# A change to a kernel

A Trainium2 kernel in raw Bass. Each change is traced through the code before it is run; then its result is given, and at the end why.

## The inputs

From the reference program:

~~~python
kernel_name = 'mk_decoder_postln_d1_seqx_r4_4f60dd'
~~~

The reference program's inputs, by name, type and shape:

~~~text
x: float32 [4, 512, 256]
ctx_1024: float32 [4, 512, 256]
L0_attn_q_w: float32 [256, 256]
L0_attn_k_w: float32 [256, 256]
L0_attn_v_w: float32 [256, 256]
L0_attn_b_w: float32 [4, 256]
L0_attn_convq_w: float32 [256, 4]
L0_attn_convk_w: float32 [256, 4]
L0_attn_convv_w: float32 [256, 4]
L0_attn_fir_s: float32 [4, 64, 3]
L0_attn_fir_l: float32 [4, 64, 31]
L0_attn_fir_wd: float32 [4, 64, 64]
L0_attn_g1_w: float32 [512, 316]
L0_attn_g1_b: float32 [512]
L0_attn_g2_w: float32 [20, 512]
L0_attn_g2_b: float32 [20]
L0_attn_value_bias: float32 [4]
L0_attn_log_temp: float32 [4]
L0_attn_floor_logit: float32 [4]
L0_attn_onorm_w: float32 [64]
L0_attn_o_w: float32 [256, 256]
L0_xattn_Wq: float32 [256, 256]
L0_xattn_bq: float32 [256]
L0_xattn_Wk: float32 [256, 256]
L0_xattn_bk: float32 [256]
L0_xattn_Wv: float32 [256, 256]
L0_xattn_bv: float32 [256]
L0_xattn_Wo: float32 [256, 256]
L0_xattn_bo: float32 [256]
L0_ffn_w_gate: int32 [768, 256]
L0_ffn_w_up: int32 [768, 256]
L0_ffn_w_down: int32 [256, 768]
~~~

## The kernel

This version passes the check below. Parts that the changes do not touch are left out, as marked.

~~~python
from contextlib import ExitStack
import numpy as np
import concourse.bass as bass
from concourse import mybir
F32 = mybir.dt.float32
I32 = mybir.dt.int32
ALU = mybir.AluOpType
ACT = mybir.ActivationFunctionType
AX = mybir.AxisListType
P = 128
B, L, D = 4, 512, 256
H, DK = 4, 64
KT = D // P
TT = L // P
BT = B * TT
# ... lines 16 to 22 left out
XH, XD = 16, 16
# ... lines 24 to 28 left out
def shape_constants():
# ... lines 30 to 55 left out
    dft[:, 1, 0] = (-1.0) ** t
    inv[0, 0], inv[0, 1] = 1.0 / L, (-1.0) ** t / L
    c["dft"] = dft.reshape(2, P, 4 * P).transpose(1, 0, 2).reshape(P, -1)
    c["idft"] = inv.reshape(P, -1)
    z = np.ones((P, 2, XH)); z[0, 0] = 0.0
    c["not_dc"] = z.reshape(P, -1)
    c["is_dc"] = (1.0 - z).reshape(P, -1)
    row = np.zeros((P, P)); row[0, 0] = L
# ... lines 64 to 73 stand in the diff
        n = int(np.prod(shape))
        v = arena[:, at:at + n]
        if len(shape) == 2:
            v = v.rearrange("p (a b) -> p a b", a=shape[0])
        elif len(shape) == 3:
            v = v.rearrange("p (a b c) -> p a b c", a=shape[0], b=shape[1])
        elif len(shape) == 4:
# ... lines 81 to 89 left out
def layer_norm(dve, scratch, b, x, buf, sig, summed, dst, done):
    v = dve
    for t in range(TT):
        dve.wait_ge(sig[summed].sem, sig[summed].at(b, t // 2 + 1))
        v.bn_stats(buf["ln"][:, t, :], x[:, t, :]).then_inc(sig["ln_st"].sem, 1)
    dve.wait_ge(sig["ln_st"].sem, sig["ln_st"].at(b, TT))
    v.memset(scratch, 0.0)
    for t in range(TT):
        v.bn_aggr(buf["mv"][:, t, :], buf["ln"][:, t, :]).then_inc(sig["ln_st"].sem, 1)
    dve.wait_ge(sig["ln_st"].sem, sig["ln_st"].at(b, 2 * TT))
    v.tensor_scalar(buf["ve"], buf["mv"][:, :, 1], 1e-5, None, ALU.add).then_inc(sig["ln_st"].sem, 1)
    dve.wait_ge(sig["ln_rs"].sem, sig["ln_rs"].at(b, 1))
    for t in range(TT):
        v.tensor_scalar(dst(t), x[:, t, :], buf["mv"][:, t, 0:1], buf["rs"][:, t:t + 1], ALU.subtract,
                        ALU.mult).then_inc(sig[done].sem, 1)
def layer(nc, dr, out):
    ctx = ExitStack()
# ... lines 107 to 114 stand in the diff
        delta = sb("delta", [P, BT, D])
        arena = sb("arena", [P, 22800])
        v_tiles = v_win[:, :, :].rearrange("p (t two) c -> p t two c", two=2)
        const_shapes = {n: a.shape[1] for n, a in shape_constants().items()}
        const = {n: sb("c_" + n, [P, w]) for n, w in const_shapes.items()}
        ident = const["ident"]
        levels = const["levels"][:, :].rearrange("p (k c) -> p k c", k=LEVELS - 1)
# ... lines 122 to 147 left out
        half_exp = sb("half_exp", [P, 2, 16])
        loaded = Signal(ctx.enter_context(nc.semaphore("loaded")), 0)
        ready = Signal(ctx.enter_context(nc.semaphore("ready")), 0)
        scratch = sb("scratch", [P, 1])[:]
        n_loads = [0]
        A1 = carve(arena, {
            "xT": (KT, L), "acc": (2, L), "qT": (KT, L), "kT": (KT, L), "vT": (KT, DK + L), "sq": (4, L),
# ... lines 155 to 172 stand in the diff
                load(qkv_w[:], dr["qkv_wT"].rearrange("(k p) n -> p k n", p=P))
                load(beta_w[:], dr["b_wT"].rearrange("(k p) n -> p k n", p=P))
                load(conv_w[:], dr["conv_w"].rearrange("(m p) j -> p m j", p=P))
                load(short_w[:], dr["fir_s"].rearrange("(k p) j -> p k j", p=P))
                for n in const:
                    load(const[n][:], dr["c_" + n])
                load(g1x_w[:], dr["g1x_wT"].rearrange("(k p) n -> p k n", p=P))
                sp.wait_ge(s1["pads"].sem, 5)
# ... lines 181 to 195 left out
                with sp.Fori(0, B) as b:
                    sp.wait_ge(s1["beta_mm"].sem, s1["beta_mm"].at(b, 0))
                    sp.dma_start(A1["xT"], dr["xT"][b].rearrange("(k p) t -> p k t", p=P)).then_inc(s1["xT_in"].sem, 16)
            @block.tensor
            def _(pe):
                mm = nc.tensor.matmul
                pe.wait_ge(loaded.sem, 16 * n_loads[0])
                pe.wait_ge(s1["pads"].sem, 5)
                with pe.Fori(0, B) as b:
                    pe.wait_ge(s1["xT_in"].sem, s1["xT_in"].at(b, 16))
                    for m in range(6):
                        pe.wait_ge(s1["conv"].sem, s1["conv"].at(b, 3 * (m - 2) if m >= 3 else 0))
# ... lines 208 to 211 left out
                    pe.wait_ge(s1["ss_eps"].sem, s1["ss_eps"].at(b, 0))
                    pe.wait_ge(s1["beta_th"].sem, s1["beta_th"].at(b, 0))
# ... lines 214 to 217 left out
                    i.then_inc(s1["beta_mm"].sem, 1)
                    pe.wait_ge(s1["squares"].sem, s1["squares"].at(b, 4))
                    pe.wait_ge(s1["beta_th"].sem, s1["beta_th"].at(b, 1))
# ... lines 221 to 226 left out
                    pe.wait_ge(s1["silu"].sem, s1["silu"].at(b, 6))
                    pe.wait_ge(s1["o_out"].sem, s1["o_out"].at(b, 0))
                    pe.wait_ge(s1["u_out"].sem, s1["u_out"].at(b, 0))
                    pe.wait_ge(s1["s_out"].sem, s1["s_out"].at(b, 0))
# ... lines 231 to 245 left out
                    for t in range(TT):
# ... lines 247 to 255 left out
                        pe.wait_ge(s1["conv"].sem, s1["conv"].at(b, 18))
# ... lines 257 to 280 left out
                    def turn_x(k, t):
# ... lines 282 to 292 left out
                        for h in range(H):
                            i = nc.tensor.transpose(bank[6 + t % 2][:, h * P:(h + 1) * P], A1["X"][:, t, h, :], ident[:])
# ... lines 295 to 297 left out
                    for k in range(1, LEVELS):
                        for t in range(TT):
# ... lines 300 to 305 left out
                            for h in range(H):
                                i = mm(bank[t % 2][:, h * DK:(h + 1) * DK], A1["ALT"][:, t, h, :],
                                       A1["X"][:, t, h, :].rearrange("p (g two s) -> p g two s", two=2, s=1 << k)[:, :, 0, :],
# ... lines 309 to 323 left out
                    for t in range(TT):
                        tok = slice(t * P, (t + 1) * P)
                        if t:
                            pe.wait_ge(s1["s_out"].sem, s1["s_out"].at(b, t))
# ... lines 328 to 334 left out
                            pe.wait_ge(s1["u_out"].sem, s1["u_out"].at(b, t))
# ... lines 336 to 343 left out
                        i.then_inc(s1["u_mm"].sem, 1)
                        pe.wait_ge(s1["u_out"].sem, s1["u_out"].at(b, t + 1))
                        if t < TT - 1:
# ... lines 347 to 350 left out
                            i.then_inc(s1["s_mm"].sem, 1)
                        if t >= 2:
                            pe.wait_ge(s1["o_out"].sem, s1["o_out"].at(b, t - 1))
# ... lines 354 to 363 left out
                        i.then_inc(s1["o_mm"].sem, 1)
            @block.scalar
            def _(act):
                a = nc.scalar.activation
                act.wait_ge(loaded.sem, 16 * n_loads[0])
                act.wait_ge(s1["pads"].sem, 5)
                a(inv_temp[:], gate_par[:, 1, :], ACT.Exp, scale=-1.0).then_inc(ready.sem, 1)
                a(floor[:], gate_par[:, 2, :], ACT.Tanh, scale=0.5).then_inc(ready.sem, 1)
                with act.Fori(0, B) as b:
                    def silu(m):
                        act.wait_ge(s1["conv"].sem, s1["conv"].at(b, 3 * m + 3))
                        dst = [A1["qT"], A1["kT"]][m // 2][:, m % 2, :] if m < 4 else A1["vT"][:, m - 4, DK:]
                        a(dst, A1["acc"][:, m % 2, :], ACT.Silu).then_inc(s1["silu"].sem, 1)
                    for m in range(6):
                        act.wait_ge(s1["proj"].sem, s1["proj"].at(b, m + 1))
                        act.wait_ge(s1["silu"].sem, s1["silu"].at(b, m - 1 if m >= 2 else 0))
                        a(A1["acc"][:, m % 2, :], bank[m % 3][:], ACT.Copy,
                          scale=conv_w[:, m, CONV_K - 1:CONV_K]).then_inc(s1["tap_last"].sem, 1)
                        if m:
                            silu(m - 1)
                    silu(5)
                    act.wait_ge(s1["beta_mm"].sem, s1["beta_mm"].at(b, 1))
                    a(A1["th"], bank[3][:, 0:16], ACT.Tanh, scale=0.5).then_inc(s1["beta_th"].sem, 1)
                    for m in range(4):
                        act.wait_ge(s1["silu"].sem, s1["silu"].at(b, m + 1))
# ... lines 389 to 412 left out
                    for t in range(TT):
                        act.wait_ge(s1["u_mm"].sem, s1["u_mm"].at(b, t + 1))
                        nc.scalar.copy(A1["U"], bank[4][:, 0:D]).then_inc(s1["u_out"].sem, 1)
            @block.vector
            def _(dve):
                v = nc.vector
                v.memset(g1s_w[32:64, :], 0.0).then_inc(s1["pads"].sem, 1)
                dve.wait_ge(loaded.sem, 16 * n_loads[0])
                dve.wait_ge(s1["pads"].sem, 5)
                dve.wait_ge(ready.sem, 2)
                v.tensor_copy(inv_temp5[:], over_last(inv_temp[:], NG)).then_inc(ready.sem, 1)
                v.tensor_scalar(floor[:], floor[:], 0.5, 0.5, ALU.mult, ALU.add).then_inc(ready.sem, 1)
                dve.wait_ge(ready.sem, 4)
                v.tensor_scalar(keep[:], floor[:], -4.0, 1.0, ALU.mult, ALU.add).then_inc(ready.sem, 1)
                g2b = g2_bias[:].rearrange("p (h g) -> p h g", g=NG)
                v.tensor_tensor(g2b[:, :, NG - 1], g2b[:, :, NG - 1], gate_par[:, 0, :], ALU.add).then_inc(ready.sem, 1)
                with dve.Fori(0, B) as b:
                    for m in range(6):
                        for j in range(1, CONV_K):
                            if j == 1:
                                dve.wait_ge(s1["tap_last"].sem, s1["tap_last"].at(b, m + 1))
                            else:
                                dve.wait_ge(s1["conv"].sem, s1["conv"].at(b, 3 * m + j - 1))
                            acc = A1["acc"][:, m % 2, j:L]
                            v.scalar_tensor_tensor(out=acc, in0=bank[m % 3][:, 0:L - j],
                                                   scalar=conv_w[:, m, CONV_K - 1 - j:CONV_K - j], in1=acc,
                                                   op0=ALU.mult, op1=ALU.add).then_inc(s1["conv"].sem, 1)
                    dve.wait_ge(s1["ssq_mm"].sem, s1["ssq_mm"].at(b, 1))
                    dve.wait_ge(s1["beta_th"].sem, s1["beta_th"].at(b, 1))
                    v.tensor_scalar(A1["ss"], bank[3][:, 16:48], 1e-6, None, ALU.add).then_inc(s1["ss_eps"].sem, 1)
                    v.tensor_scalar(A1["th"], A1["th"], 0.5, 0.5, ALU.mult, ALU.add).then_inc(s1["c_steps"].sem, 1)
                    dve.wait_ge(s1["ss_eps"].sem, s1["ss_eps"].at(b, 1))
# ... lines 445 to 459 left out
                    dve.wait_ge(s1["silu"].sem, s1["silu"].at(b, 6))
                    for k in range(KT):
                        for j in range(FIR_S):
# ... lines 463 to 468 left out
                            v.scalar_tensor_tensor(out=A1["sh"][:, k, :], in0=src, scalar=w, in1=A1["sh"][:, k, :],
                                                   op0=ALU.mult, op1=ALU.add).then_inc(s1["sh_conv"].sem, 1)
# ... lines 471 to 475 left out
                    for k in range(1, LEVELS):
# ... lines 477 to 481 left out
                        for t in range(TT):
                            n = TT * (k - 1) + t
                            dve.wait_ge(s1["w_mm"].sem, s1["w_mm"].at(b, n + 1))
                            x = evens(A1["X"][:, t, :, :], k)
# ... lines 486 to 491 left out
                    for t in range(TT):
# ... lines 493 to 496 left out
                        if t < TT - 1:
                            dve.wait_ge(s1["s_mm"].sem, s1["s_mm"].at(b, t + 1))
                            v.tensor_tensor(A1["S"][:, (t + 1) % 2, :, :], bank[5][:, 0:D].rearrange("p (k c) -> p k c", k=KT),
                                            over_tiles(const["blocks"][:], KT), ALU.mult).then_inc(s1["s_out"].sem, 1)
                        dve.wait_ge(s1["o_mm"].sem, s1["o_mm"].at(b, t + 1))
                        v.tensor_tensor(delta[:, b * TT + t, :].rearrange("p (h c) -> p h c", h=H),
                                        bank[6 + t % 2][:, 0:D].rearrange("p (h c) -> p h c", h=H),
                                        over_last(A1["rn"][:, 0, t, :], DK), ALU.mult).then_inc(s1["o_out"].sem, 1)
            @block.gpsimd
            def _(pool):
                g = nc.gpsimd
                g.memset(half_exp[:, 0, :], -0.5).then_inc(s1["pads"].sem, 1)
                g.memset(A1["vT"][:, 0, 0:DK], 0.0).then_inc(s1["pads"].sem, 1)
                g.memset(A1["vT"][:, 1, 0:DK], 0.0).then_inc(s1["pads"].sem, 1)
                g.memset(half_exp[:, 1, :], 0.5).then_inc(s1["pads"].sem, 1)
                pool.wait_ge(s1["pads"].sem, 5)
                pool.wait_ge(loaded.sem, 16 * n_loads[0])
                with pool.Fori(0, B) as b:
                    pool.wait_ge(s1["ss_eps"].sem, s1["ss_eps"].at(b, 1))
                    g.tensor_tensor(A1["rn"].rearrange("p a t h -> p (a t h)"), A1["ss"],
                                    half_exp[:, :, :].rearrange("p a n -> p (a n)"), ALU.pow).then_inc(s1["norms"].sem, 1)
                    for t in range(TT):
                        pool.wait_ge(s1["a_scaled"].sem, s1["a_scaled"].at(b, H * (t + 1)))
                        g.tensor_tensor(A1["X"][:, t, :, :], A1["AL"][:, t, :, :], over_tiles(const["level0"][:], H),
                                        ALU.mult).then_inc(s1["x_first"].sem, 1)
                        pool.wait_ge(s1["x_first"].sem, s1["x_first"].at(b, 2 * t + 1))
                        g.tensor_tensor(A1["X"][:, t, :, :], A1["X"][:, t, :, :], over_tiles(ident[:], H),
                                        ALU.add).then_inc(s1["x_first"].sem, 1)
# ... lines 525 to 535 stand in the diff
                        for f in range(2):
                            src = dr[("toep_w", "toep_l")[f]][i * 2 + h]
                            src = bass.AP(src.tensor, src.offset, [[PIECE, P], [1, DK * PIECE]])
                            sp.dma_start(toep[h][:, f * DK:(f + 1) * DK, :].rearrange("p f c -> p (f c)"), src)\
                                .then_inc(toep_in[h].sem, 16)
            @block.tensor
            def _(pe):
                with pe.Fori(0, NPIECE // 2) as i:
                    for h in range(2):
                        pe.wait_ge(toep_in[h].sem, toep_in[h].at(i, 32))
                        pe.wait_ge(s2["fir_out"].sem, s2["fir_out"].at(i, h - 1 if h else 0))
                        for c in range(PIECE):
                            mm = nc.tensor.matmul(bank[h][:, c * B * NJ:(c + 1) * B * NJ], toep[h][:, :, c],
                                                  v_win[:, :, i * (2 * PIECE) + h * PIECE + c],
                                                  start=True, stop=True)
                        mm.then_inc(s2["fir_mm"].sem, 1)
            @block.vector
            def _(dve):
                with dve.Fori(0, NPIECE // 2) as i:
                    for h in range(2):
                        dve.wait_ge(s2["fir_mm"].sem, s2["fir_mm"].at(i, h + 1))
                        nc.vector.tensor_copy(wl[:, :, bass.ds(i * (2 * PIECE) + h * PIECE, PIECE)],
                                              bank[h][:].rearrange("p (c j) -> p j c", c=PIECE))\
                            .then_inc(s2["fir_out"].sem, 1)
        A3 = carve(arena, {
            "xT": (KT, L), "x": (TT, D), "st": (TT * 3, 3, H), "tw": (NJ, 3, H), "sw": (NJ, 24), "statT": (L,),
            "hdnT": (GH // P, L), "lg": (TT, H, NG), "mx": (TT, H), "w": (TT, H, NG), "wsel": (2, TT, H),
# ... lines 563 to 573 stand in the diff
            elif n == 3:
                src = v_tiles[:, bass.ds(b * TT, TT), 1, :]
            else:
                src = [short, delta][n - 1][:, bass.ds(b * TT, TT), :]
            return src.rearrange("p t (h c) -> p t h c", h=H)
        def stat(n, s):
            if n == 0:
                return A3["tw"][:, :, s, :]
            return A3["st"].rearrange("p (t r) s h -> p t r s h", r=3)[:, :, n - 1, s, :]
# ... lines 583 to 588 stand in the diff
                    sp.wait_ge(s3["res"].sem, s3["res"].at(b, 0))
                    sp.dma_start(A3["x"], dr["x"][b].rearrange("(t p) d -> p t d", p=P)).then_inc(s3["x3_in"].sem, 16)
            @block.tensor
            def _(pe):
                mm = nc.tensor.matmul
                pe.wait_ge(s3["zeros3"].sem, 2)
                with pe.Fori(0, B) as b:
                    pe.wait_ge(s3["sw_out"].sem, s3["sw_out"].at(b, 2))
                    pe.wait_ge(s3["roots"].sem, s3["roots"].at(b, 2))
                    pe.wait_ge(s3["oT_out"].sem, s3["oT_out"].at(b, 0))
# ... lines 599 to 601 left out
                    i.then_inc(s3["st_turned"].sem, 1)
# ... lines 603 to 605 left out
                    i.then_inc(s3["st_turned"].sem, 1)
                    pe.wait_ge(s3["st_out"].sem, s3["st_out"].at(b, 2))
                    pe.wait_ge(s3["x3_in"].sem, s3["x3_in"].at(b, 32))
                    pe.wait_ge(s3["res"].sem, s3["res"].at(b, 0))
                    for m in range(GH // P):
# ... lines 611 to 615 left out
                        mm(bank[2 + m % 2][:], g1s_w[0:88, m * P:(m + 1) * P], A3["statT"][0:88, :],
                           start=False, stop=True).then_inc(s3["hdn_mm"].sem, 1)
                    pe.wait_ge(s3["gelu"].sem, s3["gelu"].at(b, GH // P))
                    pe.wait_ge(s3["lg_steps"].sem, s3["lg_steps"].at(b, 0))
# ... lines 620 to 624 left out
                    pe.wait_ge(s3["lg_steps"].sem, s3["lg_steps"].at(b, 9))
                    pe.wait_ge(s3["w_sel"].sem, s3["w_sel"].at(b, 0))
# ... lines 627 to 632 left out
                    pe.wait_ge(s3["o_norm"].sem, s3["o_norm"].at(b, 0))
# ... lines 634 to 640 left out
                    pe.wait_ge(s3["o_norm"].sem, s3["o_norm"].at(b, 2))
# ... lines 642 to 645 left out
                    pe.wait_ge(s3["oT_out"].sem, s3["oT_out"].at(b, 2))
                    for t in range(TT):
                        for k in range(KT):
                            i = mm(bank[2 + t // 2][:, (t % 2) * D:(t % 2 + 1) * D], onT[:, k, t * P:(t + 1) * P],
                                   ow_w[:, k, :], start=(k == 0), stop=(k == KT - 1))
                        if t % 2:
                            i.then_inc(s3["y_mm"].sem, 1)
            @block.scalar
            def _(act):
                a = nc.scalar.activation
                act.wait_ge(s3["zeros3"].sem, 2)
                with act.Fori(0, B) as b:
                    for n in range(4):
                        act.wait_ge(s3["red"].sem, s3["red"].at(b, 3 * (n - 1) if n >= 2 else 0))
                        T = NJ if n == 0 else TT
                        a(A3["sqb"][:, n % 2, 0:T * D].rearrange("p (t h c) -> p t h c", t=T, h=H), branch(n, b),
                          ACT.Square).then_inc(s3["sq_out"].sem, 1)
                    act.wait_ge(s3["small"].sem, s3["small"].at(b, 4))
                    a(A3["tw"][:, :, 1, :], A3["tw"][:, :, 1, :], ACT.Sqrt).then_inc(s3["roots"].sem, 1)
                    a(A3["st"][:, :, 1, :], A3["st"][:, :, 1, :], ACT.Sqrt).then_inc(s3["roots"].sem, 1)
                    act.wait_ge(s3["st_turned"].sem, s3["st_turned"].at(b, 1))
                    nc.scalar.copy(A3["statT"][64:88, :], bank[1][64:88, :]).then_inc(s3["st_out"].sem, 1)
                    act.wait_ge(s3["st_turned"].sem, s3["st_turned"].at(b, 2))
                    nc.scalar.copy(A3["statT"][0:36, :], bank[0][0:36, :]).then_inc(s3["st_out"].sem, 1)
                    for m in range(GH // P):
                        act.wait_ge(s3["hdn_mm"].sem, s3["hdn_mm"].at(b, m + 1))
                        a(A3["hdnT"][:, m, :], bank[2 + m % 2][:], ACT.Gelu, bias=g1_bias[:, m:m + 1])\
                            .then_inc(s3["gelu"].sem, 1)
                    act.wait_ge(s3["lg_steps"].sem, s3["lg_steps"].at(b, 4))
# ... lines 675 to 678 left out
                    for k in range(KT):
                        act.wait_ge(s3["o_turned"].sem, s3["o_turned"].at(b, k + 1))
                        a(onT[:, k, :], bank[k][:], ACT.Copy, scale=onorm[:, 0:1]).then_inc(s3["oT_out"].sem, 1)
            @block.vector
            def _(dve):
                v = nc.vector
                dve.wait_ge(s3["zeros3"].sem, 2)
                with dve.Fori(0, B) as b:
                    for n in range(4):
                        T = NJ if n == 0 else TT
                        v.tensor_reduce(stat(n, 0), branch(n, b), AX.X, ALU.add).then_inc(s3["red"].sem, 1)
                        v.tensor_reduce(stat(n, 2), branch(n, b), AX.X, ALU.max,
                                        apply_absolute_value=True).then_inc(s3["red"].sem, 1)
                        dve.wait_ge(s3["sq_out"].sem, s3["sq_out"].at(b, n + 1))
                        v.tensor_reduce(stat(n, 1), A3["sqb"][:, n % 2, 0:T * D].rearrange("p (t h c) -> p t h c", t=T, h=H),
                                        AX.X, ALU.add).then_inc(s3["red"].sem, 1)
                    dve.wait_ge(s3["red"].sem, s3["red"].at(b, 12))
                    for s in (A3["tw"], A3["st"]):
                        v.tensor_scalar(s[:, :, 0, :], s[:, :, 0, :], 1.0 / DK, None, ALU.mult).then_inc(s3["small"].sem, 1)
                        v.tensor_scalar(s[:, :, 1, :], s[:, :, 1, :], 1.0 / DK, 1e-8, ALU.mult, ALU.max)\
                            .then_inc(s3["small"].sem, 1)
                    dve.wait_ge(s3["roots"].sem, s3["roots"].at(b, 1))
                    dve.wait_ge(s3["small"].sem, s3["small"].at(b, 4))
                    tw = A3["tw"].rearrange("p j s h -> p j (s h)")
                    v.tensor_copy(A3["sw"][0:DK, :, 0:12], tw[0:DK, :, :]).then_inc(s3["sw_out"].sem, 1)
                    v.tensor_copy(A3["sw"][DK:P, :, 12:24], tw[DK:P, :, :]).then_inc(s3["sw_out"].sem, 1)
                    lg, w = A3["lg"], A3["w"]
# ... lines 706 to 709 left out
                    v.tensor_tensor(flat(lg), bank[4][:, 0:80].rearrange("p (t n) -> p t n", t=TT),
                                    over_tiles(g2_bias[:], TT), ALU.add).then_inc(s3["lg_steps"].sem, 1)
                    dve.wait_ge(s3["lg_steps"].sem, s3["lg_steps"].at(b, 1))
                    v.tensor_tensor(flat(lg), flat(lg), over_tiles(inv_temp5[:, :, :].rearrange("p h g -> p (h g)"), TT),
                                    ALU.mult).then_inc(s3["lg_steps"].sem, 1)
                    dve.wait_ge(s3["lg_steps"].sem, s3["lg_steps"].at(b, 2))
                    v.tensor_reduce(mx, groups(lg), AX.X, ALU.max).then_inc(s3["lg_steps"].sem, 1)
                    dve.wait_ge(s3["lg_steps"].sem, s3["lg_steps"].at(b, 3))
                    v.tensor_tensor(groups(lg), groups(lg), over_last(mx, NG), ALU.subtract).then_inc(s3["lg_steps"].sem, 1)
                    dve.wait_ge(s3["lg_exp"].sem, s3["lg_exp"].at(b, 1))
                    v.tensor_reduce(mx, groups(lg), AX.X, ALU.add).then_inc(s3["lg_steps"].sem, 1)
                    dve.wait_ge(s3["lg_steps"].sem, s3["lg_steps"].at(b, 5))
                    v.reciprocal(mx, mx).then_inc(s3["lg_steps"].sem, 1)
                    dve.wait_ge(s3["lg_steps"].sem, s3["lg_steps"].at(b, 6))
                    v.tensor_tensor(A3["mx"], A3["mx"], over_tiles(keep[:], TT), ALU.mult).then_inc(s3["lg_steps"].sem, 1)
                    dve.wait_ge(s3["lg_steps"].sem, s3["lg_steps"].at(b, 7))
                    v.tensor_tensor(groups(w), groups(lg), over_last(mx, NG), ALU.mult).then_inc(s3["lg_steps"].sem, 1)
                    dve.wait_ge(s3["lg_steps"].sem, s3["lg_steps"].at(b, 8))
                    w4 = w[:, :, :, 0:NG - 1]
                    v.tensor_tensor(w4, w4, over_tiles(over_last(floor[:], NG - 1), TT), ALU.add)\
                        .then_inc(s3["lg_steps"].sem, 1)
                    dve.wait_ge(s3["lg_steps"].sem, s3["lg_steps"].at(b, 9))
# ... lines 732 to 736 left out
                    v.tensor_copy(ws[0:DK], tw2[0:DK, :, :, 2]).then_inc(s3["w_sel"].sem, 1)
                    v.tensor_copy(ws[DK:P], tw2[DK:P, :, :, 1]).then_inc(s3["w_sel"].sem, 1)
                    dve.wait_ge(s3["w_sel"].sem, s3["w_sel"].at(b, 2))
# ... lines 740 to 743 left out
                    for i2 in range(2):
                        dve.wait_ge(s3["mix_sq"].sem, s3["mix_sq"].at(b, i2 + 1))
                        v.tensor_reduce(A3["ssh"][:, i2 * 8:i2 * 8 + 8],
                                        A3["sqb"][:, i2, 0:2 * D].rearrange("p (g c) -> p g c", c=DK), AX.X, ALU.add)\
                            .then_inc(s3["mix_ss"].sem, 1)
                    dve.wait_ge(s3["mix_ss"].sem, s3["mix_ss"].at(b, 2))
                    v.tensor_scalar(A3["ssh"], A3["ssh"], 1.0 / DK, 1e-5, ALU.mult, ALU.add).then_inc(s3["mix_ss"].sem, 1)
                    dve.wait_ge(s3["r_head"].sem, s3["r_head"].at(b, 1))
                    for i2 in range(2):
                        v.tensor_tensor(on[:, 2 * i2:2 * i2 + 2, :].rearrange("p t (h c) -> p (t h) c", h=H),
                                        bank[6 + i2][:].rearrange("p (g c) -> p g c", c=DK),
                                        over_last(A3["rh"][:, i2 * 8:i2 * 8 + 8], DK), ALU.mult).then_inc(s3["o_norm"].sem, 1)
                    for i2 in range(2):
                        dve.wait_ge(s3["y_mm"].sem, s3["y_mm"].at(b, i2 + 1))
                        v.tensor_tensor(xr[:, 2 * i2:2 * i2 + 2, :], A3["x"][:, 2 * i2:2 * i2 + 2, :],
                                        bank[2 + i2][:].rearrange("p (t c) -> p t c", t=2), ALU.add).then_inc(s3["res"].sem, 1)
                    layer_norm(dve, scratch, b, xr, A3, s3, "res", lambda t: delta[:, b * TT + t, :], "x1_out")
            @block.gpsimd
            def _(pool):
                g = nc.gpsimd
                g.memset(A3["sw"], 0.0).then_inc(s3["zeros3"].sem, 1)
                g.memset(A3["statT"], 0.0).then_inc(s3["zeros3"].sem, 1)
                with pool.Fori(0, B) as b:
                    pool.wait_ge(s3["lg_steps"].sem, s3["lg_steps"].at(b, 9))
# ... lines 768 to 774 left out
                    g.tensor_tensor(ps, ps, pd, ALU.add).then_inc(s3["p_sum"].sem, 1)
                    pool.wait_ge(s3["p_sum"].sem, s3["p_sum"].at(b, 3))
                    pool.wait_ge(s3["p_v"].sem, s3["p_v"].at(b, 1))
                    g.tensor_tensor(ps, ps, A3["pv"], ALU.add).then_inc(s3["p_sum"].sem, 1)
                    pool.wait_ge(s3["mix_ss"].sem, s3["mix_ss"].at(b, 3))
                    g.tensor_tensor(A3["rh"], A3["ssh"], half_exp[:, 0, :], ALU.pow).then_inc(s3["r_head"].sem, 1)
                    pool.wait_ge(s3["ln_st"].sem, s3["ln_st"].at(b, 9))
                    g.tensor_tensor(A3["rs"], A3["ve"], half_exp[:, 0, 0:TT], ALU.pow).then_inc(s3["ln_rs"].sem, 1)
        A4 = carve(arena, {
            "xeo": (2, 2, D), "ctx": (TT, D), "ceo": (2, 2, D), "XFT": (KT, 512), "CFT": (KT, 512), "QF": (4, D),
            "KVF": (4, 2 * D), "PR": (4, 2, D), "RD": (4, 2, XH), "CC": (2, 2, XH), "t1": (2, XH), "t2": (2, XH),
            "t3": (2, XH), "t4": (2, XH), "Es": (HALF,), "co": (L + 2,), "m8": (8,), "mr": (8,), "nb": (1,),
# ... lines 787 to 802 stand in the diff
            @block.tensor
            def _(pe):
                mm = nc.tensor.matmul
                pe.wait_ge(s4["sentinels"].sem, 2)
                with pe.Fori(0, B) as b:
                    for src, go, done, first, free in ((A4["ceo"], "ceo", "cf_mm", 2, "at4_out"), (A4["xeo"], "xeo", "xf_mm", 0, "res4")):
                        pe.wait_ge(s4[go].sem, s4[go].at(b, 2))
                        pe.wait_ge(s4[free].sem, s4[free].at(b, 0))
                        pe.wait_ge(s4["es_out"].sem, s4["es_out"].at(b, 0))
                        pe.wait_ge(s4["co_out"].sem, s4["co_out"].at(b, 0))
# ... lines 813 to 819 left out
                    pe.wait_ge(s4["af"].sem, s4["af"].at(b, 0))
                    pe.wait_ge(s4["ot_out"].sem, s4["ot_out"].at(b, 0))
# ... lines 822 to 831 left out
                    pe.wait_ge(s4["res4"].sem, s4["res4"].at(b, 0))
# ... lines 833 to 851 left out
                    pe.wait_ge(s4["at4_out"].sem, s4["at4_out"].at(b, 1))
# ... lines 853 to 866 left out
                    pe.wait_ge(s4["ot_out"].sem, s4["ot_out"].at(b, 4))
# ... lines 868 to 874 left out
            def _(act):
                a = nc.scalar.activation
                act.wait_ge(s4["sentinels"].sem, 2)
                with act.Fori(0, B) as b:
                    for d in range(KT):
                        act.wait_ge(s4["cf_mm"].sem, s4["cf_mm"].at(b, d + 1))
# ... lines 881 to 892 left out
                    nc.scalar.copy(A4["Es"][0:XH, :], bank[2][0:XH, 0:HALF]).then_inc(s4["es_out"].sem, 1)
# ... lines 894 to 906 left out
            def _(dve):
                v = nc.vector
                dve.wait_ge(s4["sentinels"].sem, 2)
                with dve.Fori(0, B) as b:
                    x1 = delta[:, bass.ds(b * TT, TT), :]
                    dve.wait_ge(s4["x2_out"].sem, s4["x2_out"].at(b, 0))
                    v.tensor_tensor(A4["xeo"][:, 0, :, :], x1[:, 0:2, :], x1[:, 2:4, :], ALU.add).then_inc(s4["xeo"].sem, 1)
# ... lines 914 to 920 left out
                    v.tensor_reduce(A4["RD"].rearrange("p a e h -> p (a e h)"),
                                    A4["PR"].rearrange("p a e (h c) -> p (a e h) c", c=XD), AX.X, ALU.add)\
# ... lines 923 to 925 left out
                    steps = [(A4["t1"], rd(1), not_dc, ALU.mult), (A4["t2"], rd(2), rd(3), ALU.subtract),
                             (A4["t4"], rd(1), is_dc, ALU.mult), (A4["CC"][:, 0, :, :], rd(0), A4["t1"], ALU.add),
                             (A4["t3"], A4["t2"], not_dc, ALU.mult), (A4["CC"][:, 1, :, :], A4["t3"], A4["t4"], ALU.add)]
# ... lines 929 to 933 left out
                    dve.wait_ge(s4["es_out"].sem, s4["es_out"].at(b, 1))
                    es, od = A4["Es"][0:XH, :], bank[2][0:XH, HALF:L]
                    v.tensor_tensor(A4["co"][0:XH, 0:HALF], es, od, ALU.add).then_inc(s4["co_out"].sem, 1)
                    v.tensor_tensor(A4["co"][0:XH, HALF:L], es, od, ALU.subtract).then_inc(s4["co_out"].sem, 1)
                    dve.wait_ge(s4["co_out"].sem, s4["co_out"].at(b, 2))
# ... lines 939 to 957 left out
                    v.tensor_tensor(A4["aeo"][0:XH, 0:HALF], lo, hi, ALU.add).then_inc(s4["a_steps"].sem, 1)
                    v.tensor_tensor(A4["aeo"][0:XH, HALF:L], lo, hi, ALU.subtract).then_inc(s4["a_steps"].sem, 1)
                    dve.wait_ge(s4["a_turned4"].sem, s4["a_turned4"].at(b, 1))
                    v.tensor_copy(A4["AT"].rearrange("p k h -> p (k h)"), bank[3][:, 0:4 * XH]).then_inc(s4["at4_out"].sem, 1)
                    dve.wait_ge(s4["af_mm"].sem, s4["af_mm"].at(b, 1))
                    af = bank[4][:, 0:4 * XH].rearrange("p (a ri h) -> p a ri h", a=2, ri=2)
                    a1, a2, a3 = (A4["AF"][:, n, :, :] for n in range(3))
                    v.tensor_copy(a1, af[:, :, 0, :]).then_inc(s4["af"].sem, 1)
                    v.tensor_tensor(a2, af[:, :, 1, :], not_dc, ALU.mult).then_inc(s4["af"].sem, 1)
                    v.tensor_tensor(A4["t1"], af[:, :, 1, :], is_dc, ALU.mult).then_inc(s4["af"].sem, 1)
                    v.tensor_tensor(A4["t2"], af[:, :, 0, :], not_dc, ALU.mult).then_inc(s4["af"].sem, 1)
                    dve.wait_ge(s4["af"].sem, s4["af"].at(b, 4))
                    v.tensor_tensor(a3, A4["t1"], A4["t2"], ALU.add).then_inc(s4["af"].sem, 1)
                    hd = lambda x: x.rearrange("p e (h c) -> p e h c", c=XD)
                    v.tensor_tensor(hd(ab(0)), hd(spectra("vr")), over_last(a1, XD), ALU.mult).then_inc(s4["of_v"].sem, 1)
                    dve.wait_ge(s4["af"].sem, s4["af"].at(b, 5))
# ... lines 974 to 977 left out
                    v.tensor_tensor(A4["OF"][:, 1::2, :], ab(2), ab(3), ALU.add).then_inc(s4["of"].sem, 1)
                    for m in range(KT):
                        dve.wait_ge(s4["eb_out"].sem, s4["eb_out"].at(b, m + 1))
                        eb, od = A4["Eb"][:, m, :], bank[5 + m][:, HALF:L]
                        v.tensor_tensor(A4["oT"][:, m, 0:HALF], eb, od, ALU.add).then_inc(s4["ot_out"].sem, 1)
                        v.tensor_tensor(A4["oT"][:, m, HALF:L], eb, od, ALU.subtract).then_inc(s4["ot_out"].sem, 1)
                    dve.wait_ge(s4["x1b_out"].sem, s4["x1b_out"].at(b, 1))
                    for i2 in range(2):
                        dve.wait_ge(s4["y4_mm"].sem, s4["y4_mm"].at(b, i2 + 1))
                        v.tensor_tensor(A4["xr"][:, 2 * i2:2 * i2 + 2, :], A4["x1b"][:, 2 * i2:2 * i2 + 2, :],
                                        bank[[7, 0][i2]][:].rearrange("p (t c) -> p t c", t=2), ALU.add)\
                            .then_inc(s4["res4"].sem, 1)
                    layer_norm(dve, scratch, b, A4["xr"], A4, s4, "res4", lambda t: short[:, b * TT + t, :], "x2_out")
            @block.gpsimd
            def _(pool):
                g = nc.gpsimd
                g.memset(A4["co"][:, L:L + 2], -BIG).then_inc(s4["sentinels"].sem, 1)
                g.memset(A4["mr"], -BIG).then_inc(s4["sentinels"].sem, 1)
                with pool.Fori(0, B) as b:
                    c = A4["ctx"]
                    pool.wait_ge(s4["ctx_in"].sem, s4["ctx_in"].at(b, 16))
                    pool.wait_ge(s4["cf_mm"].sem, s4["cf_mm"].at(b, 0))
                    g.tensor_tensor(A4["ceo"][:, 0, :, :], c[:, 0:2, :], c[:, 2:4, :], ALU.add).then_inc(s4["ceo"].sem, 1)
                    g.tensor_tensor(A4["ceo"][:, 1, :, :], c[:, 0:2, :], c[:, 2:4, :], ALU.subtract).then_inc(s4["ceo"].sem, 1)
                    pool.wait_ge(s4["res4"].sem, s4["res4"].at(b, 0))
                    g.tensor_tensor(A4["x1b"], delta[:, bass.ds(b * TT, TT), :], over_tiles(xo_b[:], TT), ALU.add)\
# ... lines 1004 to 1008 left out
                    pool.wait_ge(s4["af"].sem, s4["af"].at(b, 5))
                    a2 = A4["AF"][:, 1, :, :]
                    hd = lambda x: x.rearrange("p e (h c) -> p e h c", c=XD)
                    g.tensor_tensor(hd(ab(1)), hd(spectra("vi")), over_last(a2, XD), ALU.mult).then_inc(s4["of_g"].sem, 1)
                    g.tensor_tensor(hd(ab(3)), hd(spectra("vr")), over_last(a2, XD), ALU.mult).then_inc(s4["of_g"].sem, 1)
                    pool.wait_ge(s4["ln_st"].sem, s4["ln_st"].at(b, 9))
                    g.tensor_tensor(A4["rs"], A4["ve"], half_exp[:, 0, 0:TT], ALU.pow).then_inc(s4["ln_rs"].sem, 1)
# ... lines 1016 to 1027 stand in the diff
                                 dr[name].rearrange("(k p) n -> p k n", p=P)).then_inc(s5["w_in"].sem, 16)
# ... lines 1029 to 1035 stand in the diff
                pe.wait_ge(s5["w_f32"].sem, 3)
                with pe.Fori(0, B) as b:
                    pe.wait_ge(s5["x2_copy"].sem, s5["x2_copy"].at(b, 1))
                    for k in range(KT):
                        for t in range(TT):
                            i = nc.tensor.transpose(bank[k][:, t * P:(t + 1) * P], A5["x2"][:, t, k * P:(k + 1) * P], ident[:])
                        i.then_inc(s5["x_turned5"].sem, 1)
                    pe.wait_ge(s5["x2T_out"].sem, s5["x2T_out"].at(b, 2))
                    for m in range(MF):
                        for w, first, done in (("wg", 2, "gate_mm"), ("wu", 4, "up_mm")):
                            pe.wait_ge(s5["h_out"].sem, s5["h_out"].at(b, m - 1 if m >= 2 else 0))
# ... lines 1047 to 1049 left out
                            i.then_inc(s5[done].sem, 1)
                    pe.wait_ge(s5["h_out"].sem, s5["h_out"].at(b, MF))
                    pe.wait_ge(s5["res5"].sem, s5["res5"].at(b, 0))
                    for t in range(TT):
# ... lines 1054 to 1056 left out
                        if t % 2:
                            i.then_inc(s5["y5_mm"].sem, 1)
            @block.scalar
            def _(act):
                act.wait_ge(s5["w_in"].sem, 48)
                wi = A5["wi"].bitcast(I32)
                for n, w in enumerate(("wg", "wu", "wd")):
                    nc.scalar.activation(A5[w].rearrange("p k n -> p (k n)"), wi[:, n, :], ACT.Copy, scale=1.0 / 127.0)\
                        .then_inc(s5["w_f32"].sem, 1)
                with act.Fori(0, B) as b:
                    for k in range(KT):
                        act.wait_ge(s5["x_turned5"].sem, s5["x_turned5"].at(b, k + 1))
                        nc.scalar.copy(A5["x2T"][:, k, :], bank[k][:]).then_inc(s5["x2T_out"].sem, 1)
                    for m in range(MF):
                        act.wait_ge(s5["gate_mm"].sem, s5["gate_mm"].at(b, m + 1))
                        act.wait_ge(s5["h_out"].sem, s5["h_out"].at(b, m - 1 if m >= 2 else 0))
                        nc.scalar.activation(A5["sg"][:, m % 2, :], bank[2 + m % 2][:], ACT.Silu)\
                            .then_inc(s5["gate_silu"].sem, 1)
            @block.vector
            def _(dve):
                v = nc.vector
                with dve.Fori(0, B) as b:
                    for m in range(MF):
                        dve.wait_ge(s5["gate_silu"].sem, s5["gate_silu"].at(b, m + 1))
                        dve.wait_ge(s5["up_mm"].sem, s5["up_mm"].at(b, m + 1))
                        v.tensor_tensor(A5["hT"][:, m, :], A5["sg"][:, m % 2, :], bank[4 + m % 2][:], ALU.mult)\
                            .then_inc(s5["h_out"].sem, 1)
                    for i2 in range(2):
                        dve.wait_ge(s5["y5_mm"].sem, s5["y5_mm"].at(b, i2 + 1))
                        v.tensor_tensor(A5["xr"][:, 2 * i2:2 * i2 + 2, :], A5["x2"][:, 2 * i2:2 * i2 + 2, :],
                                        bank[6 + i2][:].rearrange("p (t c) -> p t c", t=2), ALU.add).then_inc(s5["res5"].sem, 1)
                    dve.wait_ge(s5["stored"].sem, s5["stored"].at(b, 0))
                    layer_norm(dve, scratch, b, A5["xr"], A5, s5, "res5", lambda t: A5["y"][:, t, :], "y_out")
            @block.gpsimd
            def _(pool):
                with pool.Fori(0, B) as b:
                    pool.wait_ge(s5["res5"].sem, s5["res5"].at(b, 0))
                    nc.gpsimd.tensor_copy(A5["x2"], short[:, bass.ds(b * TT, TT), :]).then_inc(s5["x2_copy"].sem, 1)
                    pool.wait_ge(s5["ln_st"].sem, s5["ln_st"].at(b, 9))
                    nc.gpsimd.tensor_tensor(A5["rs"], A5["ve"], half_exp[:, 0, 0:TT], ALU.pow).then_inc(s5["ln_rs"].sem, 1)
def kernel(**inputs):
# ... lines 1098 to 1101 left out
    a = {n: np.asarray(v) for n, v in inputs.items()}
# ... lines 1103 to 1110 left out
    arrays = {
        "x": a["x"], "xT": np.ascontiguousarray(a["x"].transpose(0, 2, 1)), "ctx": a["ctx_1024"],
# ... lines 1113 to 1127 left out
    arrays.update({"c_" + n: v for n, v in shape_constants().items()})
    arrays = {n: np.ascontiguousarray(v) for n, v in arrays.items()}
    nc = _bacc.Bacc("TRN2", target_bir_lowering=False, num_devices=1)
    dr = {n: nc.dram_tensor("in_" + n, v.shape, mybir.dt.from_np(v.dtype), kind="ExternalInput").ap()
          for n, v in arrays.items()}
    out = nc.dram_tensor("out_0", (B, L, D), F32, kind="ExternalOutput").ap()
    layer(nc, dr, out)
    r = _run(nc, [{"in_" + n: v for n, v in arrays.items()}], core_ids=[0])
    return r.results[0]["out_0"]
~~~

## The check

Each version is built for the chip and then run in the instruction-level simulator with its race detector on. The run must end, and the outputs must be finite and agree with the reference within bounds. A version can fail by a data race, a semaphore race, a deadlock, NaN or inf, wrong values, a read of memory that it has not written, or a refusal by the build. The simulator fills memory that was never written with NaN and refuses most reads of bytes that still belong to an earlier tile.

## Change 1, to the kernel above

~~~diff
--- before.py
+++ after.py
@@ -64,10 +64,10 @@
     c["dc_row"] = row
     return {n: np.ascontiguousarray(a.astype(np.float32).reshape(P, -1)) for n, a in c.items()}
 class Signal:
-    def __init__(self, sem, per_round):
-        self.sem, self.n = sem, per_round
+    def __init__(self, sem, per_round, base=0):
+        self.sem, self.n, self.base = sem, per_round, base
     def at(self, rnd, k):
-        return rnd * self.n + k
+        return rnd * self.n + (self.base + k)
 def carve(arena, sizes, at=0):
     out = {}
     for name, shape in sizes.items():
@@ -107,8 +107,9 @@
     with ctx:
         def sb(name, shape, dt=F32):
             return ctx.enter_context(nc.sbuf_tensor(name, shape, dt))
-        def signals(stage, names):
-            return {n: Signal(ctx.enter_context(nc.semaphore(f"{n}_{stage}")), k) for n, k in names.items()}
+        def signals(stage, names, from_one):
+            return {n: Signal(ctx.enter_context(nc.semaphore(f"{n}_{stage}")), k, int(n in from_one))
+                    for n, k in names.items()}
         bank = [ctx.enter_context(nc.psum_tensor(f"bank{i}", [P, 512], F32)) for i in range(8)]
         v_win = sb("v_win", [P, B * NJ, D])
         short = sb("short", [P, BT, D])
@@ -155,18 +156,21 @@
             "sh": (KT, L), "k_tok": (TT, D), "v_sc": (TT, D), "AL": (TT, H, P), "ALT": (TT, H, P),
             "atT": (TT, H, P), "X": (TT, H, P), "XT": (TT, H, P), "Z": (TT, H, P // 2), "R": (D,), "U": (D,),
             "S": (2, KT, P), "ss": (32,), "rn": (2, TT, H), "rec": (16,), "th": (16,), "C": (TT, H)})
+        free_1 = ("beta_mm", "beta_th", "conv", "o_out", "s_out", "silu", "ss_eps", "u_out")
         s1 = signals(1, {
             "xT_in": 16, "proj": 6, "tap_last": 6, "conv": 18, "silu": 6, "squares": 4, "beta_mm": 1, "ssq_mm": 1,
             "v_turned": 4, "k_turned": 2, "sh_turned": 2, "v_out": 4, "k_out": 2, "sh_out": 2, "sh_conv": 6,
             "beta_th": 1, "ss_eps": 1, "norms": 1, "c_steps": 3, "gram": 4, "a_scaled": 16, "attn_mm": 4,
             "attn_out": 8, "v_scaled": 1, "x_first": 8, "a_turned": 4, "at_out": 4, "z_mm": 24, "z_out": 24,
             "w_mm": 24, "x_out": 24, "x_turned": 28, "xt_out": 24, "xt_last": 4, "ks_mm": 3, "r_out": 3,
-            "u_mm": 4, "u_out": 4, "s_mm": 3, "s_out": 3, "o_mm": 4, "o_out": 4, "pads": 0})
+            "u_mm": 4, "u_out": 4, "s_mm": 3, "s_out": 3, "o_mm": 4, "o_out": 4, "pads": 0}, free_1)
         def evens(ap, k):
             return ap.rearrange("p h (g two s) -> p (h g) two s", two=2, s=1 << k)[:, :, 0, :]
         with nc.Block() as block:
             @block.sync
             def _(sp):
+                for n in free_1:
+                    sp.sem_inc(s1[n].sem, 1)
                 def load(dst, src):
                     sp.dma_start(dst, src).then_inc(loaded.sem, 16)
                     n_loads[0] += 1
@@ -525,11 +529,14 @@
         wl = arena[:, 0:B * NJ * D].rearrange("p (j c) -> p j c", c=D)
         toep = [arena[:, B * NJ * D + i * 2 * DK * PIECE:B * NJ * D + (i + 1) * 2 * DK * PIECE]
                 .rearrange("p (f c) -> p f c", c=PIECE) for i in range(2)]
-        s2 = signals(2, {"toep_in0": 32, "toep_in1": 32, "fir_mm": 2, "fir_out": 2})
+        free_2 = ("fir_mm", "fir_out")
+        s2 = signals(2, {"toep_in0": 32, "toep_in1": 32, "fir_mm": 2, "fir_out": 2}, free_2)
         toep_in = [s2["toep_in0"], s2["toep_in1"]]
         with nc.Block() as block:
             @block.sync
             def _(sp):
+                for n in free_2:
+                    sp.sem_inc(s2[n].sem, 1)
                 with sp.Fori(0, NPIECE // 2) as i:
                     for h in range(2):
                         sp.wait_ge(s2["fir_mm"].sem, s2["fir_mm"].at(i, h - 1 if h else 0))
@@ -563,11 +570,12 @@
             "sqb": (2, 2048), "pwl": (TT, 2, D), "pv": (TT, D), "ps": (TT, D), "ssh": (TT * H,),
             "rh": (TT * H,), "ln": (TT, 6), "mv": (TT, 2), "ve": (TT,), "rs": (TT,)}, at=B * NJ * D)
         on, onT, xr = A3["pv"], A3["pwl"].rearrange("p t a c -> p (t a c)")[:, 0:KT * L].rearrange("p (k t) -> p k t", k=KT), A3["ps"]
+        free_3 = ("hdn_mm", "lg_steps", "oT_out", "o_norm", "red", "res", "w_sel")
         s3 = signals(3, {
             "x3_in": 32, "sq_out": 4, "red": 12, "small": 4, "roots": 2, "sw_out": 2, "st_turned": 2, "st_out": 2,
             "hdn_mm": 4, "gelu": 4, "lg_mm": 1, "lg_steps": 9, "lg_exp": 1, "w_twice": 1, "w_sel": 2, "p_wl": 2,
             "p_v": 1, "p_sum": 4, "mix_mm": 2, "mix_sq": 2, "mix_ss": 3, "r_head": 1, "o_norm": 2, "o_turned": 2,
-            "oT_out": 2, "y_mm": 2, "res": 2, "ln_st": 9, "ln_rs": 1, "x1_out": 4, "zeros3": 0})
+            "oT_out": 2, "y_mm": 2, "res": 2, "ln_st": 9, "ln_rs": 1, "x1_out": 4, "zeros3": 0}, free_3)
         def branch(n, b):
             if n == 0:
                 src = wl[:, bass.ds(b * NJ, NJ), :]
@@ -583,6 +591,8 @@
         with nc.Block() as block:
             @block.sync
             def _(sp):
+                for n in free_3:
+                    sp.sem_inc(s3[n].sem, 1)
                 with sp.Fori(0, B) as b:
                     sp.wait_ge(s3["hdn_mm"].sem, s3["hdn_mm"].at(b, 0))
                     sp.dma_start(A3["xT"], dr["xT"][b].rearrange("(k p) t -> p k t", p=P)).then_inc(s3["x3_in"].sem, 16)
@@ -787,16 +797,19 @@
             "rep": (L + 2,), "ex": (L,), "e6": (TOPK,), "s6": (1,), "r6": (1,), "aeo": (L,), "AT": (4, XH),
             "AF": (3, 2, XH), "OF": (4, D), "Eb": (KT, HALF), "oT": (KT, L), "x1b": (TT, D), "xr": (TT, D),
             "ln": (TT, 6), "mv": (TT, 2), "ve": (TT,), "rs": (TT,)})
+        free_4 = ("af", "at4_out", "ceo", "cf_mm", "co_out", "es_out", "ot_out", "res4", "x2_out")
         s4 = signals(4, {
             "ctx_in": 16, "xeo": 2, "ceo": 2, "xf_mm": 2, "cf_mm": 2, "xf_out": 2, "cf_out": 2, "qf_mm": 2, "kvf_mm": 4,
             "qf_out": 2, "kvf_out": 4, "prod_v": 2, "prod_g": 2, "corr_red": 1, "cc": 6, "corr_mm": 1, "es_out": 1,
             "co_out": 2, "top": 3, "rep_out": 1, "exps": 2, "a_steps": 5, "a_turned4": 1, "at4_out": 1, "af_mm": 1, "af": 5,
             "of_v": 2, "of_g": 2, "of": 2, "ot_mm": 2, "eb_out": 2, "ot_out": 4, "y4_mm": 2, "x1b_out": 1, "res4": 2,
-            "ln_st": 9, "ln_rs": 1, "x2_out": 4, "sentinels": 0})
+            "ln_st": 9, "ln_rs": 1, "x2_out": 4, "sentinels": 0}, free_4)
         ab = lambda i: A4["PR"][:, i, :, :]
         with nc.Block() as block:
             @block.sync
             def _(sp):
+                for n in free_4:
+                    sp.sem_inc(s4[n].sem, 1)
                 with sp.Fori(0, B) as b:
                     sp.wait_ge(s4["ceo"].sem, s4["ceo"].at(b, 0))
                     sp.dma_start(A4["ctx"], dr["ctx"][b].rearrange("(t p) d -> p t d", p=P)).then_inc(s4["ctx_in"].sem, 16)
@@ -1016,12 +1029,15 @@
         A5 = carve(arena, {"wi": (3, KT * HID), "wg": (KT, HID), "wu": (KT, HID), "wd": (MF, D),
                            "x2": (TT, D), "x2T": (KT, L), "sg": (2, L), "hT": (MF, L), "xr": (TT, D), "y": (TT, D),
                            "ln": (TT, 6), "mv": (TT, 2), "ve": (TT,), "rs": (TT,)})
+        free_5 = ("h_out", "res5", "stored")
         s5 = signals(5, {"w_in": 0, "w_f32": 0, "x2_copy": 1, "x_turned5": 2, "x2T_out": 2, "gate_mm": 6, "up_mm": 6,
                       "gate_silu": 6, "h_out": 6, "y5_mm": 2, "res5": 2, "ln_st": 9, "ln_rs": 1, "y_out": 4,
-                      "stored": 16})
+                      "stored": 16}, free_5)
         with nc.Block() as block:
             @block.sync
             def _(sp):
+                for n in free_5:
+                    sp.sem_inc(s5[n].sem, 1)
                 wi = A5["wi"].bitcast(I32)
                 for n, (name, k) in enumerate((("w_gateT", KT), ("w_upT", KT), ("w_downT", MF))):
                     sp.dma_start(wi[:, n, :].rearrange("p (k n) -> p k n", k=k),
@@ -1029,7 +1045,7 @@
                 with sp.Fori(0, B) as b:
                     sp.wait_ge(s5["y_out"].sem, s5["y_out"].at(b, 4))
                     sp.dma_start(out[b].rearrange("(t p) d -> p t d", p=P), A5["y"]).then_inc(s5["stored"].sem, 16)
-                sp.wait_ge(s5["stored"].sem, 16 * B)
+                sp.wait_ge(s5["stored"].sem, s5["stored"].at(B, 0))
             @block.tensor
             def _(pe):
                 mm = nc.tensor.matmul
~~~

### Trace

1. The hunks, in order.
- `Signal` gains `base`, and `at` returns `rnd * n + (base + k)`.
- `signals` takes `from_one` and gives the named signals base 1.
- Stage 1: `free_1` (8 names), with `sp.sem_inc(s1[n].sem, 1)` first on the sync queue.
- Stage 2: `free_2` = fir_mm, fir_out, with the same increments.
- Stage 3: `free_3` = hdn_mm, lg_steps, oT_out, o_norm, red, res, w_sel, with increments before the sync loop.
- Stage 4: `free_4` (9 names), the same.
- Stage 5: `free_5` = h_out, res5, stored; the closing wait becomes `stored.at(B, 0)`.
No buffer, bank or shape changes.

2. Arithmetic. For a listed signal every threshold rises by 1 and the sync queue supplies that 1. Example: `conv.at(0, 18)` is 19 = 1 + 18, and `conv.at(3, 18)` is 3*18 + 19 = 73 = 1 + 4*18. Does any printed wait bypass `at`? Literal waits exist for `loaded`, `pads`, `ready`, `zeros3`, `sentinels`, `w_in` and `w_f32`; none is listed. The old literal `16 * B` on `stored` becomes 4*16 + 1 = 65, equal to the total. Counts agree.

3. Can the shift deadlock? Each `sem_inc` stands before any wait on the sync queue in its block. In stage 1 it precedes the loads and `pads`. No consumer is needed for it to issue, so all thresholds are reachable.

4. The new hazard is different. Before, a free wait in round 0 was `>= 0`. Now it is `>= 1`, and it can be met by the sync increment or by the first increment of the ordinary producer. It is unambiguous only when that producer cannot increment until some engine has passed a wait that only the sync increment could meet. The Trainium skill's overview says engines have their own instruction streams and synchronize only through semaphores, so sync's early position in its queue orders nothing on another engine by itself.

5. Stage 1.
- `beta_mm`: sync waits for 1 after its own increment, then loads xT; the tensor engine waits `xT_in` 16 before it can produce `beta_mm`. Closed.
- `conv`: the tensor engine waits `conv.at(0, 0)` = 1 for m = 0 before `proj`; the vector engine increments `conv` only after `tap_last`, which follows `proj`. Closed. At m = 3 the wait is 4 = 1 + 3.
- `silu`: scalar waits 1 itself before producing; m = 2 waits 2.
- `beta_th`, `ss_eps`: the tensor engine waits 1 on both before the increment of `beta_mm`; the scalar producer needs `beta_mm` 2, and the vector producer needs `ssq_mm`, whose matmul block comes after `beta_mm`.
- `o_out`, `u_out`, `s_out`: all waited at 1 by the tensor engine before the `o_mm`, `u_mm` and `s_mm` that their producers need. Closed for the printed lines.

6. Stage 2, trips i = 0, a middle one, the last. `fir_mm` waits on sync are 2i + 1 for h = 0 and h = 1. At i = 0 sync meets 1 with its own increment, then issues the toep DMAs; the tensor engine needs those before `fir_mm`. `fir_out` is waited at 1 by the tensor engine before its first `fir_mm`, and the vector copy waits `fir_mm` 2. A middle i asks 2i + 1 of a full earlier round, and the last trip follows the same count. Closed.

7. Stage 3, other than `red`.
- `hdn_mm` and `res`: sync waits 1 before the xT and x loads, and the tensor engine needs `x3_in` 32 before `hdn_mm`. `res` needs `y_mm`, later still.
- `oT_out`: the tensor engine waits 1 before the turns.
- `lg_steps`: the tensor engine waits 1 before the block that leads to `lg_mm`; the vector wait for `lg_mm` is in lines left out, but the vector read of `bank[4]` depends on that product.
- `o_norm`: waited before the mix products, and the vector producer needs `r_head`.
- `w_sel`: waited before the products in left-out lines 627 to 632; the wait that guards the vector copies is also left out, so this stays unjudged.

8. Stage 3, `red`. Scalar waits `red.at(b, 3 * (n - 1) if n >= 2 else 0)`, so at b = 0, n = 0 it waits `red >= 1`. The vector producer starts with `dve.wait_ge(s3["zeros3"].sem, 2)`, and then at n = 0 runs `v.tensor_reduce(stat(n, 0), ...).then_inc(s3["red"].sem, 1)` and a second one, before its first wait, `sq_out` 1. `zeros3` is raised by the two gpsimd memsets, which wait for nothing from sync. So does any line put `sp.sem_inc(s3["red"].sem, 1)` before the vector engine's first increment? Sync's first waits come after its increments and signal nobody except through `x3_in`, which the vector engine does not wait on here. The scalar wait that would witness the increment sits beside the vector engine, not ahead of it.

9. Values for the two orders. Sync first: `red` 1 releases scalar. Sync late: vector reduces give 1 and 2, and the first of them releases scalar. At n = 2 the threshold is 4: with sync, three vector increments; without it, four. The wait can therefore be met by different increments. Is data harmed? A missing sync increment only makes the vector work further along, so the `sqb` half is still free. The values survive, but the semaphore is raced by two unordered increments against a wait. `red.at(0, 12)` = 13 needs all 13, so it is exact.

10. Stage 4. `ceo`: sync waits before the ctx load that gpsimd needs. `cf_mm`: gpsimd waits before `ceo`. `es_out`, `co_out`, `at4_out`, `res4`: the tensor engine waits early in the round. `x2_out`: the vector engine waits 1 itself. `af`, `ot_out`: waited by the tensor engine at 1 before the products for them. Closed on printed lines.

11. Stage 5. `h_out` is waited by the tensor engine and scalar before the vector product; `res5` by gpsimd before `x2_copy`. `stored` mixes a 1 with DMA 16s: the vector engine waits 1, 17, 33, 49, each the full count. The Trainium skill's DMA page says a DMA semaphore should be dedicated and 0 at first DMA use; here it is 1. The sums still need every completion, so this is a lesser doubt.

12. Weighing: the `red` signal has two unordered incrementers and a wait either can meet, on every schedule and before the stage 5 doubt. The forecast is a semaphore race in stage 3.

Verdict before the run: it fails with a semaphore race (chance of passing: 17 in 100).

### Result

The version failed with a semaphore race.

~~~text
SemaphoreRace: DVE (I-2240) increments semaphore 151:red_3 from 1 to 2 and is not ordered after Activation (I-3358)'s wait for it >= 1, which can be met by SP (I-1988) (incremented it to 1) and also by this update: on hardware the wait may pass after either.
~~~

## Trying a fix

Step 8 found it: `red_3` is `red`; SP I-1988 is the sync `sem_inc`, DVE I-2240 a vector reduce taking 1 to 2, Activation I-3358 scalar's wait for 1. Vector's increments must follow sync's; one wait before vector's loop supplies that and keeps `red` in `free_3`.

~~~diff
--- before.py
+++ after.py
@@ -694,4 +694,5 @@
                 v = nc.vector
                 dve.wait_ge(s3["zeros3"].sem, 2)
+                dve.wait_ge(s3["red"].sem, s3["red"].at(0, 0))
                 with dve.Fori(0, B) as b:
                     for n in range(4):
~~~

Before vector's first reduce only sync can raise `red`, so the new wait for 1 is unambiguous. Every vector increment then follows the increment that scalar's wait counts. Totals stay 13 after round 0, and sync increments before any of its waits, so no deadlock arises. The other listed signals look ordered, `w_sel` and `lg_steps` likely through left-out waits. `stored`, starting at 1 under DMA increments, remains the chief doubt. Chance of passing: 87 in 100.

The patched version passed the check.

The pass confirms that vector's wait for 1, met only by sync, removes the ambiguity; the patched version was not run on a chip. The patch cures the fault and keeps all of `free_3`; it gives up only vector's freedom to begin its reduces ahead of sync. Ordering vector's first reduces after scalar's wait would also do: only sync could then meet that wait, so they would follow sync's increment too. For `w_sel` and `lg_steps` the forecast guessed at left-out lines.

## Why change 1 failed

An increment that a wait for at least a count did not count is safe when it is ordered after the wait, or after the increments that the wait counted; ordered after neither, it races if the wait can also be met by it in place of one that was counted. Before the change scalar's first wait was `>= 0`, which needs no increment, so vector's early reduces had nothing to compete with.

On a chip the values would likely hold (not run): at n = 0 and 1 no `sqb` half of that round is in use, and the n = 2 threshold of 4 needs at least the three reduces of n = 0.

The trace in hindsight. Step 8 decided it: the vector engine's two reduces come before any wait tied to sync. Step 9's sums recount correctly: n = 2 asks for 4, met by three vector increments with sync's or four without. Step 12 holds as well: the ambiguity is in the code, and the reported order is one instance of it. Step 11's doubt about `stored` starting at 1 is settled for the checker, since the patched version keeps it in `free_5`; the chip is not run. Step 4's "only when" is too narrow: a producer ordered after sync's increment through another semaphore, such as one that a later sync DMA raises, is safe as well. Steps 5, 7 and 10 rested partly on left-out lines; the pass shows those signals acceptable to the checker.

To carry over. When a free-slot wait rises from 0 to 1 with the 1 supplied by another queue, check that the ordinary producer cannot make its first increment before the waiting engine has passed that wait, or else that its first increment is ordered after the one that supplies the 1, by its own wait for that 1 or through another semaphore.
